# A change to a kernel

A Trainium2 kernel in raw Bass. Each change is traced through the code before it is run; then its result is given, and at the end why.

## The inputs

From the reference program:

~~~python
kernel_name = 'mk_vit_tower_d1_tok_img256_94b556'
~~~

The reference program's inputs, by name, type and shape:

~~~text
x: float32 [8, 3, 512, 512]
L0_tok_Wp: float32 [768, 256]
L0_tok_bp: float32 [256]
L0_tok_W1: float32 [2, 256]
L0_tok_b1: float32 [256]
L0_tok_W2: float32 [256, 256]
L0_tok_b2: float32 [256]
L0_attn_ln_gamma: float32 [256]
L0_attn_ln_beta: float32 [256]
L0_attn_W_qkv: float32 [768, 256]
L0_attn_W_gate: float32 [256, 256]
L0_attn_b_gate: float32 [256]
L0_attn_W_final: float32 [256, 256]
L0_attn_b_final: float32 [256]
L0_ffn_W1: float32 [256, 1024]
L0_ffn_b1: float32 [1024]
L0_ffn_Wg: float32 [1024, 8]
L0_ffn_bg: float32 [8]
L0_ffn_Wd: float32 [8, 1024, 256]
L0_ffn_bd: float32 [8, 256]
~~~

## The kernel

This version passes the check below. Parts that the changes do not touch are left out, as marked.

~~~python
from contextlib import ExitStack
import concourse.bass as bass
from concourse import mybir
F32 = mybir.dt.float32
F32R = mybir.dt.float32r
I32 = mybir.dt.int32
ALU = mybir.AluOpType
ACT = mybir.ActivationFunctionType
AX_X = mybir.AxisListType.X
P = 128
IMAGES = 8
TOKENS = 1024
TILES = TOKENS // P
ALL_TILES = IMAGES * TILES
D = 256
DC = D // P
KC = 3 * 16 * 16 // P
HALF = TOKENS // 2
HEADS, HD = 8, 32
GROUPS = HEADS // 4
STEPS = HEADS * TILES
HID = 1024
HC = HID // P
EXPERTS = 8
SLOTS = ALL_TILES + EXPERTS
GROUP = 2
SORT_GROUPS = SLOTS // GROUP
WD_BUFFERS = 4
WD_PIECES = 2 * EXPERTS
G_STEPS = STEPS // GROUPS
PR = 8
SR = 2
O_BANK, SPARE = 4, 6
EPS = 1e-5
SCALE = float(HD) ** -0.5
def vit_layer_kernel(nc, x, w_patch, pos_in, pos_w1, pos_w2, pos_bias, ln_gamma, ln_beta, w_qk, w_v,
                     w_gate, b_gate, w_final, b_final, w_ffn1, b_ffn1, w_router, b_router, w_down,
                     b_down, identity, pick_in, upper, rank, slot_start, column, token_id, out):
    xn_rows = nc.dram_tensor("xn_rows", (ALL_TILES * P, D), F32).ap()
    h_rows = nc.dram_tensor("h_rows", (ALL_TILES * P, D), F32).ap()
    h_view = h_rows.rearrange("(b t p) d -> b p t d", b=IMAGES, t=TILES)
    xn_view = xn_rows.rearrange("(b t p) d -> b p t d", b=IMAGES, t=TILES)
    out_rows = out.rearrange("b t d -> (b t) d")
    with ExitStack() as ctx:
        def sem(name):
            return ctx.enter_context(nc.semaphore(name))
        def tensor(stack, name, shape, dt=F32):
            return stack.enter_context(nc.sbuf_tensor(name, shape, dt))
        ps = ctx.enter_context(nc.psum_tensor("ps", [P, 8, 512], F32))
        ident = tensor(ctx, "ident", [P, P])
        wf1 = tensor(ctx, "wf1", [P, 2, DC, HID], F32R)
        bf1 = tensor(ctx, "bf1", [P, HC])
        ones = tensor(ctx, "ones", [P, P])
        logits = tensor(ctx, "logits", [P, ALL_TILES, EXPERTS])
        up = tensor(ctx, "up", [P, P])
        rnk = tensor(ctx, "rnk", [P, EXPERTS])
        brt = tensor(ctx, "brt", [P, EXPERTS])
        sst = tensor(ctx, "sst", [P, SLOTS])
        tid = tensor(ctx, "tid", [P, ALL_TILES])
        col = tensor(ctx, "col", [P, P])
        sa = ExitStack()
        wp = tensor(sa, "wp", [P, KC, D])
        wqk = tensor(sa, "wqk", [P, DC, 2 * D])
        wv = tensor(sa, "wv", [P, DC, D])
        wg = tensor(sa, "wg", [P, DC, D])
# ... lines 66 to 99 left out
        lt = tensor(rear, "lt", [P, 4, HALF])[:, 0, :]
        ht = tensor(rear, "ht", [P, HC, HALF])
        rear.close()
        posin = pr[0:3, 0, :]
        posw1 = pr[0:3, 1, 0:D]
        sa.close()
        sc = ExitStack()
        slot_prob = tensor(sc, "slot_prob", [P, SLOTS])
        slot_from = tensor(sc, "slot_from", [P, SLOTS], I32)
        slot_to = tensor(sc, "slot_to", [P, SLOTS], I32)
        slot_expert = tensor(sc, "slot_expert", [P, SLOTS], I32)
        wd = tensor(sc, "wd", [P, 2, EXPERTS, HC, D], F32R)
        bd = tensor(sc, "bd", [1, EXPERTS, D])
        sb = ExitStack()
        prob = tensor(sb, "prob", [P, ALL_TILES])
        place_i = tensor(sb, "place_i", [P, ALL_TILES], I32)
        low_f = tensor(sb, "low_f", [P, ALL_TILES])
        high_f = tensor(sb, "high_f", [P, ALL_TILES])
        row_hot = tensor(sb, "row_hot", [P, 2, 8, P])
        slot_val = tensor(sb, "slot_val", [P, 2, 8, 2, SLOTS])
        ee = tensor(sb, "ee", [P, ALL_TILES, EXPERTS])
        oh = tensor(sb, "oh", [P, ALL_TILES, EXPERTS])
        tot = tensor(sb, "tot", [P, ALL_TILES, EXPERTS])
        run = tensor(sb, "run", [P, ALL_TILES, EXPERTS])
        red = tensor(sb, "red", [P, 4, ALL_TILES])
        onesf = tensor(sb, "onesf", [P, ALL_TILES])
        cnt_i = tensor(sb, "cnt_i", [P, 2, EXPERTS], I32)
        cnt = tensor(sb, "cnt", [P, 3, EXPERTS])
        slot_f = tensor(sb, "slot_f", [P, 2, SLOTS])
        place_f = tensor(sb, "place_f", [P, ALL_TILES])
        low_i = tensor(sb, "low_i", [P, ALL_TILES], I32)
        wd_raw = tensor(sb, "wd_raw", [P, WD_BUFFERS, HC // 2, D])
        sb.close()
        idx = tensor(sc, "idx", [P, 2, GROUP], I32)
        xg = tensor(sc, "xg", [P, 2, GROUP, D])
        xgt = tensor(sc, "xgt", [P, 2, 2, DC, GROUP * P], F32R)
        hraw = tensor(sc, "hraw", [P, 2, GROUP * P])
        hg = tensor(sc, "hg", [P, 2, 2, HC, GROUP * P], F32R)
        back = tensor(sc, "back", [P, 2, GROUP], I32)
        pcol = tensor(sc, "pcol", [P, 2, GROUP])
        hr = tensor(sc, "hr", [P, 2, GROUP, D])
        sc.close()
        S = {}
        for name in ("consts setup pos_in pos_mm pos_relu pos_mm2 pos_done x_in0 x_in1 emb_mm emb_h "
                     "stats1 stats2 stats3 var1 var2 var3 eps1 eps2 eps3 rstd1 rstd2 rstd3 pow_ready "
                     "a_ready n_ready xn_ready tr_mm tr_read h_sum ha_ready qk_mm qk_hi qk_lo v_mm v_read "
                     "g_mm g_exp g_one g_ready stack0 stack1 score_mm max_done exp_done rinv_done vs_ready "
                     "pv_mm og_ready fin_mm fin_h h_out xn_out xt_mm xt_high xt_read ff_mm ff_act lg_mm lt_ready "
                     "lg2_mm lg_done bd_in wd_in0 wd_in1 wd_in2 wd_in3 wd_high wd_low chain r_exp r_oh r_mm slots_ready hot_ready val_ready sort_mm "
                     "idx_ready xg_in0 xg_in1 gt_mm gt_high gt_read wf1_high gf_mm gf_act hid_high hid_low "
                     "y_mm y_ready y_out0 y_out1 slots_in back_idx hr_in0 hr_in1 pcol_ready").split():
            S[name] = sem(name)
        def both(name):
            return S[name + "0"], S[name + "1"]
        x_in, stacked = both("x_in"), both("stack")
        xg_in, y_out, hr_in = (both(k) for k in ("xg_in", "y_out", "hr_in"))
        wd_in = [S[f"wd_in{i}"] for i in range(WD_BUFFERS)]
        FULL = 16 * GROUP
        def wd_piece(part, m):
            return wd[:, part].rearrange("p e k d -> p (e k) d")[:, bass.ds(m * (HC // 2), HC // 2), :]
        posr = nt
        posw2 = at[:, 0, 0:DC * D].rearrange("p (c d) -> p c d", c=DC)
        posbias = at[0:2, 1, 0:D]
        wf1_in = a[:].rearrange("p (c t) d -> p c (t d)", c=DC)
        N_CONSTS = 20
        def wait(eng, name, value):
            if not isinstance(value, int) or value > 0:
                eng.wait_ge(S[name] if isinstance(name, str) else name, value)
        def hold(eng, name, value):
            if not isinstance(value, int):
                value = eng.to_reg(value)
                eng.wait_ge(S["setup"], 1)
            wait(eng, name, value)
        def over_images(eng, body):
            body(0, 0, False, True)
            with eng.Fori(0, (IMAGES - 2) // 2) as j:
                body(j * 2 + 1, 1, True, True)
                body(j * 2 + 2, 0, True, True)
            body(IMAGES - 1, (IMAGES - 1) % 2, True, False)
        def over_groups(eng, body):
            body(0, 0)
            body(1, 1)
            with eng.Fori(1, SORT_GROUPS // 2) as j:
                body(j * 2, 0)
                body(j * 2 + 1, 1)
        def over_pairs(eng, count, body):
            body(0)
            with eng.Fori(1, count) as j:
                body(j)
        QK1_AT = {m: divmod(m, 2) for m in range(8)}
        EMBED_AT = {8 + m: divmod(m, 3) for m in range(24)}
        TURN_AT = {G_STEPS + 3 + j: j for j in range(8)}
# ... lines 192 to 194 left out
        NORM_AT = {2 + t: t for t in range(TILES)}
        INVERT_AT = {11 + 2 * q: q for q in range(8)}
        SCALE_AT = {4 * i + 4: i for i in range(15) if i != 7}
        WEIGH_AT = {k: [(i, j) for i in range(15) if i != 7 for j in range(4)
# ... lines 199 to 202 left out
        def _(sp):
            for dst, src in ((posin, pos_in), (posw1, pos_w1), (posw2, pos_w2), (posbias, pos_bias)):
                sp.dma_start(dst, src).then_inc(S["pos_in"], 16)
            for dst, src in ((wp[:], w_patch), (ident[:], identity), (vecs[:, 0, :], ln_gamma),
                             (vecs[:, 1, :], ln_beta), (vecs[:, 2, :], b_gate), (wqk[:], w_qk), (wv[:], w_v),
# ... lines 208 to 210 left out
                             (col[:], column)):
                sp.dma_start(dst, src).then_inc(S["consts"], 16)
            def load_tile(b, t):
                sp.dma_start(xt[:, t % 2], x[b, t]).then_inc(x_in[t % 2], 16)
            def load_rest(b):
                for t in range(2, TILES):
                    hold(sp, "emb_mm", b * TILES + t - 1)
                    load_tile(b, t)
            def load_stack(b, g):
                hold(sp, "qk_lo", b * 8 + 4 * (g + 1))
                hold(sp, "score_mm", b * STEPS + g * G_STEPS)
                for hh in range(4):
                    for r in range(3):
                        src = slice(32 * hh, 32 * hh + 32)
                        dst = slice(32 * r, 32 * r + 32)
                        sp.dma_start(stq[dst, hh, :].bitcast(F32), qk[src, 0, r % 2, :].bitcast(F32)
                                     ).then_inc(stacked[g], 16)
                        sp.dma_start(stk[dst, hh, :].bitcast(F32), qk[src, 1, r // 2, :].bitcast(F32)
                                     ).then_inc(stacked[g], 16)
# ... lines 230 to 232 left out
            def image(b, par, before, after):
                load_stack(b, 0)
                if after:
                    for t in range(2):
                        hold(sp, "emb_mm", b * TILES + 7 + t)
                        load_tile(b + 1, t)
                    load_rest(b + 1)
                load_stack(b, 1)
            over_images(sp, image)
            sp.wait_ge(S["lg_done"], 2 * IMAGES)
            sp.wait_ge(S["h_out"], 16 * IMAGES)
            sp.wait_ge(S["xn_out"], 16 * IMAGES)
            sp.dma_start(bd[:], b_down).then_inc(S["bd_in"], 16)
            def load_down(j):
                for i in range(WD_BUFFERS):
                    hold(sp, "wd_low", j * WD_BUFFERS + i + 1 - WD_BUFFERS)
                    sp.dma_start(wd_raw[:, i], w_down[j * WD_BUFFERS + i]).then_inc(wd_in[i], 16)
            over_pairs(sp, WD_PIECES // WD_BUFFERS, load_down)
            for i in range(2):
                sp.wait_ge(y_out[i], 16 * GROUP * (SORT_GROUPS // 2))
        @block.gpsimd
        def _(pool):
            nc.gpsimd.memset(half_neg[:], -0.5).then_inc(S["pow_ready"], 1)
            pool.wait_ge(S["pow_ready"], 1)
            def root(ln, b):
                hold(pool, f"var{ln}", b + 1)
                nc.gpsimd.tensor_scalar(vare[:, ln - 1], mv[:, ln - 1, :, 1], EPS, None, ALU.add
                                        ).then_inc(S[f"eps{ln}"], 1)
                wait(pool, f"eps{ln}", b + 1)
                nc.gpsimd.tensor_tensor(rstd[:, ln - 1], vare[:, ln - 1], half_neg[:], ALU.pow
                                        ).then_inc(S[f"rstd{ln}"], 1)
            def front(b, par):
                root(1, b)
                root(2, b)
                h = hres[:, par]
                hold(pool, "n_ready", b + 1)
                nc.gpsimd.tensor_tensor(h, h, a[:], ALU.add).then_inc(S["h_sum"], 1)
                wait(pool, "h_sum", b + 1)
                nc.gpsimd.tensor_tensor(h, h, bfin[:, None, :].broadcast_to([P, TILES, D]), ALU.add
                                        ).then_inc(S["ha_ready"], 1)
            def add_one(b):
                for j in range(4):
                    piece = gate[:, j // 2, (j % 2) * HALF:(j % 2 + 1) * HALF]
                    hold(pool, "g_exp", b * 4 + j + 1)
                    nc.gpsimd.tensor_scalar(piece, piece, 1.0, None, ALU.add).then_inc(S["g_one"], 1)
            def store_rear(b, par):
                hold(pool, "fin_h", b * 4 + 4)
                nc.gpsimd.dma_start(h_view[b], hres[:, par]).then_inc(S["h_out"], 16)
                hold(pool, "xn_ready", b + 1)
                nc.gpsimd.dma_start(xn_view[b], n[:]).then_inc(S["xn_out"], 16)
            front(0, 0)
            def image(b, par, before, after):
                if before:
                    root(3, b - 1)
                add_one(b)
                if before:
                    store_rear(b - 1, 1 - par)
                if after:
                    front(b + 1, 1 - par)
            over_images(pool, image)
            root(3, IMAGES - 1)
            store_rear(IMAGES - 1, (IMAGES - 1) % 2)
            def split_down(j):
                for i in range(WD_BUFFERS):
                    m = j * WD_BUFFERS + i
                    hold(pool, "wd_high", m + 1)
                    nc.gpsimd.tensor_tensor(wd_piece(1, m), wd_raw[:, i], wd_piece(0, m).bitcast(F32), ALU.subtract
                                            ).then_inc(S["wd_low"], 1)
            over_pairs(pool, WD_PIECES // WD_BUFFERS, split_down)
            pool.wait_ge(S["slots_in"], 1)
            pool.wait_ge(S["h_out"], 16 * IMAGES)
            pool.wait_ge(S["xn_out"], 16 * IMAGES)
            def gather_rows(g, i):
                hold(pool, "gt_mm", g * 2 - 2)
                hold(pool, hr_in[i], (g - i) * (FULL // 2))
                nc.gpsimd.tensor_copy(idx[:, i], slot_from[:, bass.ds(g * GROUP, GROUP)]).then_inc(S["idx_ready"], 1)
                hold(pool, "idx_ready", g + 1)
                for t in range(GROUP):
                    nc.gpsimd.indirect_dma_start(
                        xg[:, i, t, :], None, xn_rows,
                        bass.IndirectOffsetOnAxis(idx[:, i, t:t + 1], 0)).then_inc(xg_in[i], 16)
            def scatter_rows(g, i):
                hold(pool, "y_ready", g * 2 + 2)
                hold(pool, y_out[i], (g - i) * (FULL // 2))
                nc.gpsimd.tensor_copy(back[:, i], slot_to[:, bass.ds(g * GROUP, GROUP)]).then_inc(S["back_idx"], 1)
                hold(pool, "back_idx", g + 1)
                for t in range(GROUP):
                    nc.gpsimd.indirect_dma_start(
                        out_rows, bass.IndirectOffsetOnAxis(back[:, i, t:t + 1], 0), hr[:, i, t, :], None,
                        bounds_check=ALL_TILES * P - 1, oob_is_err=False).then_inc(y_out[i], 16)
            def gather_stream(g, i):
                hold(pool, y_out[i], (g - i) * (FULL // 2))
                for t in range(GROUP):
                    nc.gpsimd.indirect_dma_start(
                        hr[:, i, t, :], None, h_rows,
                        bass.IndirectOffsetOnAxis(idx[:, i, t:t + 1], 0)).then_inc(hr_in[i], 16)
            def turn(g, i):
                gather_rows(g + 1, 1 - i)
                scatter_rows(g - 2, i)
                gather_stream(g, i)
# ... lines 333 to 348 left out
        def _(pe):
            mm = nc.tensor.matmul
            def spare(j):
                return ps[:, SPARE + j % 2, :]
            pe.wait_ge(S["pos_in"], 16 * 4)
            for c in range(DC):
                for hf in range(2):
                    mm(ps[:, 2 * c + hf, :], posw1[:, c * P:(c + 1) * P], posin[:, hf * HALF:(hf + 1) * HALF],
                       start=True, stop=True).then_inc(S["pos_mm"], 1)
            pe.wait_ge(S["pos_relu"], 4)
            pe.wait_ge(S["setup"], 1)
            for t in range(TILES):
                o = ps[:, 4 + t // 2, (t % 2) * D:(t % 2 + 1) * D]
                for c in range(DC):
                    mm(o, posr[:, c, t * P:(t + 1) * P], posw2[:, c, :], start=(c == 0), stop=False, skip_group_check=True)
                mm(o, ones[0:2, :], posbias, start=False, stop=True, skip_group_check=True).then_inc(S["pos_mm2"], 1)
            pe.wait_ge(S["pos_done"], 4)
            def embed(b, t, part):
                if part == 0:
                    wait(pe, x_in[t % 2], b * 64 + 16 * (t // 2 + 1))
                    if t >= 2:
                        wait(pe, "emb_h", b * TILES + t - 1)
                for k in range(2 * part, 2 * part + 2):
                    last = mm(spare(t)[:, 0:D], xt[:, t % 2, k, :], wp[:, k, :], start=(k == 0), stop=(k == KC - 1))
                if part == 2:
                    last.then_inc(S["emb_mm"], 1)
            def turn(b, j):
                hf, w = j // 4, j % 4
                wait(pe, "n_ready", b + 1)
                if j >= 2:
                    wait(pe, "tr_read", b * 8 + j - 1)
                src, c = (n, a)[w // 2], w % 2
                for t in range(4):
                    last = nc.tensor.transpose(spare(j)[:, t * P:(t + 1) * P],
                                               src[:, 4 * hf + t, c * P:(c + 1) * P], ident[:])
                last.then_inc(S["tr_mm"], 1)
            def project(b, g, j, c):
                hf, w = j // 2, j % 2
                if j >= 2 and c == 0:
                    wait(pe, "qk_lo", b * 8 + 4 * g + j - 1)
                last = mm(spare(j), wqk[:, c, w * D + g * P:w * D + (g + 1) * P],
                          nt[:, c, hf * HALF:(hf + 1) * HALF], start=(c == 0), stop=(c == DC - 1))
                if c == DC - 1:
                    last.then_inc(S["qk_mm"], 1)
            def score(b, k):
                g, i, hh = k // G_STEPS, (k % G_STEPS) // 4, k % 4
                if k % G_STEPS == 0:
                    wait(pe, stacked[g], (b * 24 + 24) * 16)
                if k >= SR:
                    wait(pe, "exp_done", b * STEPS + k - SR + 1)
                for j in range(2):
                    last = mm(ps[:, 2 * (k % SR) + j, :], stq[:, hh, i * P:(i + 1) * P],
                              stk[:, hh, j * 512:(j + 1) * 512], start=True, stop=True)
                last.then_inc(S["score_mm"], 1)
# ... lines 403 to 425 left out
            def gates(b, c2, hf):
                for c in range(DC):
                    last = mm(spare(hf), wg[:, c, c2 * P:(c2 + 1) * P],
                              at[:, c, hf * HALF:(hf + 1) * HALF], start=(c == 0), stop=(c == DC - 1))
                last.then_inc(S["g_mm"], 1)
# ... lines 431 to 442 left out
            def norm_turn(b, exps):
                wait(pe, "xn_ready", b + 1)
                for j in range(4):
                    hf, c = j // 2, j % 2
                    if j % 2 == 0:
                        wait(pe, "exp_done", exps - 1 + j // 2)
                    for t in range(4):
                        last = nc.tensor.transpose(ps[:, j, t * P:(t + 1) * P],
                                                   n[:, 4 * hf + t, c * P:(c + 1) * P], ident[:])
                    last.then_inc(S["xt_mm"], 1)
            def hidden(b, hf, k, bank):
                half = slice(hf * HALF, (hf + 1) * HALF)
                for c in range(DC):
                    w_high, w_low = wf1[:, 0, c, k * P:(k + 1) * P], wf1[:, 1, c, k * P:(k + 1) * P]
                    mm(spare(bank), w_high, nt_high[:, c, half], start=(c == 0), stop=False)
                    mm(spare(bank), w_high, nt_low[:, c, half], start=False, stop=False)
                    last = mm(spare(bank), w_low, nt_high[:, c, half], start=False, stop=(c == DC - 1))
                last.then_inc(S["ff_mm"], 1)
            def partial_logits(b, hf, bank):
                wait(pe, "ff_act", b * 16 + 8 * hf + 8)
                for k in range(HC):
                    cg = 32 * (k % 4)
                    last = mm(spare(bank)[cg:cg + 32, :], wr[:, k, :], ht[:, k, :], start=(k < 4), stop=(k >= 4))
                last.then_inc(S["lg_mm"], 1)
            def turn_logits(b, hf, bank):
                wait(pe, "lt_ready", b * 2 + hf + 1)
                for t in range(4):
                    last = mm(spare(bank)[:, t * EXPERTS:(t + 1) * EXPERTS], lt[:, t * P:(t + 1) * P], pick[:],
                              start=True, stop=True)
                last.then_inc(S["lg2_mm"], 1)
            def router(b):
                for k in range(HC):
                    if k == 0:
                        wait(pe, "xt_read", b * 4 + 4)
                    if k >= 2:
                        wait(pe, "ff_act", b * 16 + k - 1)
                    hidden(b, 0, k, k)
                partial_logits(b, 0, 0)
                hidden(b, 1, 0, 1)
                turn_logits(b, 0, 0)
                for k in range(1, HC):
                    if k == 2:
                        wait(pe, "lg_done", b * 2 + 1)
                    else:
                        wait(pe, "ff_act", b * 16 + 8 + (k - 1 if k > 2 else 1))
                    hidden(b, 1, k, 1 if k == 1 else k)
# ... lines 489 to 501 left out
            def image(b, par, before, after):
# ... lines 503 to 517 left out
                for k in range(STEPS):
# ... lines 519 to 544 left out
                    if after and k in TURN_AT:
                        if before and TURN_AT[k] == 0:
                            wait(pe, "lg_done", b * 2)
                        turn(b + 1, TURN_AT[k])
                    if after and k in QK0_AT:
# ... lines 550 to 555 left out
            over_images(pe, image)
            for j in range(4):
                weigh(IMAGES - 1, 15, j)
            final(IMAGES - 1)
            pe.wait_ge(S["fin_h"], IMAGES * 4)
            norm_turn(IMAGES - 1, IMAGES * STEPS)
            router(IMAGES - 1)
            partial_logits(IMAGES - 1, 1, 0)
            turn_logits(IMAGES - 1, 1, 1)
            pe.wait_ge(S["r_oh"], 1)
            oh_flat = oh[:].rearrange("p t e -> p (t e)")
            mm(ps[:, 0, :], up[:], oh_flat, start=True, stop=True)
            mm(ps[:, 1, :], ones[:], oh_flat, start=True, stop=True).then_inc(S["r_mm"], 1)
            def sort(j, first, last):
                for i in range(2):
                    wait(pe, "val_ready", j * 2 + i + 1)
                    for t in range(8):
                        done = mm(ps[:, 2, 0:2 * SLOTS], row_hot[:, i, t, :], slot_val[:, i, t],
                                  start=(first and i == 0 and t == 0), stop=(last and i == 1 and t == 7),
                                  skip_group_check=True)
                    done.then_inc(S["sort_mm"], 1)
            SORT_PAIRS = ALL_TILES // 16
            sort(0, True, False)
            with pe.Fori(1, SORT_PAIRS - 1) as j:
                sort(j, False, False)
            sort(SORT_PAIRS - 1, False, True)
            pe.wait_ge(S["slots_ready"], 1)
            def turn_group(g, i):
                wait(pe, xg_in[i], (g - i) * (FULL // 2) + FULL)
                for c in range(DC):
                    wait(pe, "gt_read", g * 2 + c - 1)
                    for t in range(GROUP):
                        last = nc.tensor.transpose(ps[:, c, t * P:(t + 1) * P],
                                                   xg[:, i, t, c * P:(c + 1) * P], ident[:])
                    last.then_inc(S["gt_mm"], 1)
            def group_hidden(g, i):
                wait(pe, "gt_read", g * 2 + 2)
                for k in range(HC):
                    wait(pe, "gf_act", g * 8 + k - 3)
                    for c in range(DC):
                        for part, (w_part, x_part) in enumerate(((0, 0), (0, 1), (1, 0))):
                            last = mm(ps[:, 2 + k % 4, 0:GROUP * P], wf1[:, w_part, c, k * P:(k + 1) * P],
                                      xgt[:, i, x_part, c, :], start=(c == 0 and part == 0),
                                      stop=(c == DC - 1 and part == 2))
                    last.then_inc(S["gf_mm"], 1)
            def group_rows(g, i):
                wait(pe, "hid_low", g * 8 + 8)
                for t in range(GROUP):
                    wait(pe, "y_ready", g * 2 + t - 1)
                    e = pe.value_load(slot_expert[0:1, bass.ds(g * GROUP + t, 1)], min_val=0, max_val=EXPERTS - 1)
                    o = ps[:, 6 + t, 0:D]
                    for k in range(HC):
                        for h_part, w_part in ((0, 0), (0, 1), (1, 0)):
                            mm(o, hg[:, i, h_part, k, t * P:(t + 1) * P], wd[:, w_part, bass.ds(e, 1), k, :],
                               start=(k == 0 and h_part == w_part), stop=False)
                    mm(o, ones[0:1, :], bd[0:1, bass.ds(e, 1), :], start=False, stop=True).then_inc(S["y_mm"], 1)
            def stage(g, i):
                group_hidden(g, i)
                turn_group(g + 1, 1 - i)
                group_rows(g - 1, 1 - i)
            turn_group(0, 0)
            group_hidden(0, 0)
            turn_group(1, 1)
            pe.wait_ge(S["wd_low"], WD_PIECES)
            pe.wait_ge(S["bd_in"], 16)
            stage(1, 1)
            with pe.Fori(1, SORT_GROUPS // 2 - 1) as j:
                stage(j * 2, 0)
                stage(j * 2 + 1, 1)
            stage(SORT_GROUPS - 2, 0)
            group_hidden(SORT_GROUPS - 1, 1)
            group_rows(SORT_GROUPS - 2, 0)
            group_rows(SORT_GROUPS - 1, 1)
        @block.scalar
        def _(act):
            actv = nc.scalar.activation
            def spare(j):
                return ps[:, SPARE + j % 2, :]
            for j in range(4):
                act.wait_ge(S["pos_mm"], j + 1)
                actv(posr[:, j // 2, (j % 2) * HALF:(j % 2 + 1) * HALF], ps[:, j, :], ACT.Relu).then_inc(S["pos_relu"], 1)
            for j in range(4):
                act.wait_ge(S["pos_mm2"], 2 * j + 2)
                actv(posb[:, 2 * j:2 * j + 2, :].rearrange("p t d -> p (t d)"), ps[:, 4 + j, :], ACT.Identity
                     ).then_inc(S["pos_done"], 1)
            act.wait_ge(S["consts"], 16 * N_CONSTS)
            actv(wf1[:, 0], wf1_in, ACT.Identity).then_inc(S["wf1_high"], 1)
            def turned(b, j):
                hf, w = j // 4, j % 4
                wait(act, "tr_mm", b * 8 + j + 1)
                if w < 2:
                    actv(nt[:, w, hf * HALF:(hf + 1) * HALF], spare(j), ACT.Identity,
                         bias=beta[:, w:w + 1], scale=gamma[:, w:w + 1]).then_inc(S["tr_read"], 1)
                else:
                    actv(at[:, w - 2, hf * HALF:(hf + 1) * HALF], spare(j), ACT.Identity).then_inc(S["tr_read"], 1)
            def high(b, g, j):
                hf, w = j // 2, j % 2
                wait(act, "qk_mm", b * 8 + 4 * g + j + 1)
                if j == 0:
                    if g == 0:
                        wait(act, stacked[1], b * 24 * 16)
                    else:
                        wait(act, stacked[0], (b * 24 + 24) * 16)
                actv(qk[:, w, 0, hf * HALF:(hf + 1) * HALF], spare(j), ACT.Identity,
                     scale=(SCALE if w == 0 else 1.0)).then_inc(S["qk_hi"], 1)
            def gated_exp(b, c, hf):
                wait(act, "g_mm", b * 4 + 2 * c + hf + 1)
                actv(gate[:, c, hf * HALF:(hf + 1) * HALF], spare(hf), ACT.Exp,
                     bias=nbgate[:, c:c + 1], scale=-1.0).then_inc(S["g_exp"], 1)
            def router(b):
                for j in range(4):
                    wait(act, "xt_mm", b * 4 + j + 1)
                    actv(nt_high[:, j % 2, (j // 2) * HALF:(j // 2 + 1) * HALF], ps[:, j, :], ACT.Identity).then_inc(S["xt_high"], 1)
                for hf in range(2):
                    for k in range(HC):
                        bank = 1 if hf == 1 and k == 0 else k
                        wait(act, "ff_mm", b * 16 + 8 * hf + k + 1)
                        if hf == 1:
                            wait(act, "lg_mm", b * 2 + 1)
                        actv(ht[:, k, :], spare(bank), ACT.Gelu, bias=bf1[:, k:k + 1]).then_inc(S["ff_act"], 1)
            for j in range(8):
                turned(0, j)
            for j in range(4):
                high(0, 0, j)
            def image(b, par, before, after):
                for j in range(4):
                    wait(act, "v_mm", b * 4 + j + 1)
                    wait(act, "vs_ready", b * 16)
                    actv(v[:, 2 * j:2 * j + 2, :].rearrange("p t d -> p (t d)"), spare(j), ACT.Identity
                         ).then_inc(S["v_read"], 1)
                if before:
                    wait(act, "fin_mm", b * 4)
                for j in range(4):
                    gated_exp(b, j // 2, j % 2)
                for k in range(STEPS):
                    if k == G_STEPS and before:
                        router(b - 1)
                    wait(act, "max_done", b * STEPS + k + 1)
                    if before and k == G_STEPS + 2:
                        wait(act, "lg2_mm", b * 2)
                    if before and k == G_STEPS + 4:
                        wait(act, "lg_mm", b * 2)
                    if k >= PR:
                        wait(act, "pv_mm", b * 16 + (k - PR) // 4 + 1)
                    actv(pr[:, k % PR, :], ps[:, 2 * (k % SR):2 * (k % SR) + 2, :].rearrange("p a n -> p (a n)"),
                         ACT.Exp, bias=nmax[:, k % 16:k % 16 + 1], accum_out=rsum[:, k % 16:k % 16 + 1]
                         ).then_inc(S["exp_done"], 1)
                    if after and k in TURN_AT:
                        turned(b + 1, TURN_AT[k])
                    if k in QK1_AT and QK1_AT[k][1] == 1:
                        high(b, 1, QK1_AT[k][0])
                    if after and k in QK0_AT and QK0_AT[k][1] == 1:
                        high(b + 1, 0, QK0_AT[k][0])
            over_images(act, image)
            router(IMAGES - 1)
            act.wait_ge(S["r_exp"], 1)
            actv(ee[:], ee[:], ACT.Exp).then_inc(S["r_exp"], 1)
            def high_down(j):
                for i in range(WD_BUFFERS):
                    wait(act, wd_in[i], j * 16 + 16)
                    actv(wd_piece(0, j * WD_BUFFERS + i), wd_raw[:, i], ACT.Identity).then_inc(S["wd_high"], 1)
            over_pairs(act, WD_PIECES // WD_BUFFERS, high_down)
            def group_hidden(g, i):
                for c in range(DC):
                    wait(act, "gt_mm", g * 2 + c + 1)
                    actv(xgt[:, i, 0, c, :], ps[:, c, 0:GROUP * P], ACT.Identity).then_inc(S["gt_high"], 1)
                for k in range(HC):
                    wait(act, "gf_mm", g * 8 + k + 1)
                    wait(act, "hid_low", g * 8 + k - 1)
                    actv(hraw[:, k % 2, :], ps[:, 2 + k % 4, 0:GROUP * P], ACT.Gelu, bias=bf1[:, k:k + 1]
                         ).then_inc(S["gf_act"], 1)
            over_groups(act, group_hidden)
        @block.vector
        def _(dve):
            V = nc.vector
            def spare(j):
                return ps[:, SPARE + j % 2, :]
            V.memset(ones[:], 1.0).then_inc(S["setup"], 1)
            dve.wait_ge(S["consts"], 16 * N_CONSTS)
            V.tensor_scalar(nbgate[:], bgate, -1.0, None, ALU.mult).then_inc(S["setup"], 1)
            dve.wait_ge(S["setup"], 2)
            dve.wait_ge(S["wf1_high"], 1)
            V.tensor_tensor(wf1[:, 1], wf1_in, wf1[:, 0].bitcast(F32), ALU.subtract
                            ).then_inc(S["setup"], 1)
            def stats(src, b, ln):
                for t in range(TILES):
                    last = V.bn_stats(bst[:, ln - 1, t, :], src[:, t, :])
                last.then_inc(S[f"stats{ln}"], 1)
                hold(dve, f"stats{ln}", b + 1)
                for t in range(TILES):
                    last = V.bn_aggr(mv[:, ln - 1, t, :], bst[:, ln - 1, t, :])
                last.then_inc(S[f"var{ln}"], 1)
            def normalise(dst, src, b, ln, done):
                hold(dve, f"rstd{ln}", b + 1)
                for t in range(TILES):
                    last = V.tensor_scalar(dst[:, t, :], src[:, t, :], mv[:, ln - 1, t, 0:1],
                                           rstd[:, ln - 1, t:t + 1], ALU.subtract, ALU.mult)
                last.then_inc(S[done], 1)
            def embedded(b, par, t):
                wait(dve, "emb_mm", b * TILES + t + 1)
                if t == 0:
                    wait(dve, "h_out", b * 16 - 16)
                V.tensor_tensor(hres[:, par, t, :], spare(t)[:, 0:D], posb[:, t, :], ALU.add).then_inc(S["emb_h"], 1)
            def norm_1(b, par):
                wait(dve, "emb_h", b * TILES + TILES)
                stats(hres[:, par], b, 1)
                normalise(a, hres[:, par], b, 1, "a_ready")
            def stats_2(b):
                wait(dve, "a_ready", b + 1)
                stats(a, b, 2)
            def norm_2(b, before):
                if before:
                    wait(dve, "xn_out", b * 16 - 16)
                    wait(dve, "xt_mm", b * 4 - 4)
                normalise(n, a, b, 2, "n_ready")
            def low(b, g, j):
                hf, w = j // 2, j % 2
                wait(dve, "qk_hi", b * 8 + 4 * g + j + 1)
                V.scalar_tensor_tensor(
                    qk[:, w, 1, hf * HALF:(hf + 1) * HALF], spare(j), SCALE if w == 0 else 1.0,
                    qk[:, w, 0, hf * HALF:(hf + 1) * HALF].bitcast(F32), ALU.mult, ALU.subtract
                ).then_inc(S["qk_lo"], 1)
            def scale_v(b, gi):
                g, i = gi // TILES, gi % TILES
                col = (4 * gi) % 16
                wait(dve, "exp_done", b * STEPS + 4 * gi + 4)
                V.reciprocal(rinv[:, gi % 2, :], rsum[:, col:col + 4]).then_inc(S["rinv_done"], 1)
                wait(dve, "rinv_done", b * 16 + gi + 1)
                wait(dve, "pv_mm", b * 16 + gi - 1)
                V.tensor_tensor(vs[:, gi % 2], v[:, i, g * P:(g + 1) * P].rearrange("p (a d) -> p a d", a=4),
                                rinv[:, gi % 2, :, None].broadcast_to([P, 4, HD]), ALU.mult).then_inc(S["vs_ready"], 1)
            def invert(b, c, q):
                if q % 4 == 0:
                    wait(dve, "g_one", b * 4 + 2 * c + q // 4 + 1)
                piece = gate[:, c, q * P:(q + 1) * P]
                V.reciprocal(piece, piece).then_inc(S["g_ready"], 1)
            def gated(b, g):
                wait(dve, "pv_mm", b * 16 + 8 * (g + 1))
                wait(dve, "g_ready", b * 16 + 8 * (g + 1))
                for j in range(2):
                    piece = gate[:, g, j * 512:(j + 1) * 512]
                    V.tensor_tensor(piece, ps[:, O_BANK + j, :], piece, ALU.mult).then_inc(S["og_ready"], 1)
            def added(b, par):
                h = hres[:, par].rearrange("p t d -> p (t d)")
                wait(dve, "ha_ready", b + 1)
                for j in range(4):
                    wait(dve, "fin_mm", b * 4 + j + 1)
                    V.tensor_tensor(h[:, j * 512:(j + 1) * 512], h[:, j * 512:(j + 1) * 512], spare(j), ALU.add
                                    ).then_inc(S["fin_h"], 1)
            def stats_3(b, par):
                wait(dve, "fin_h", b * 4 + 4)
                stats(hres[:, par], b, 3)
            def norm_3(b, par, t):
                if t == 0:
                    wait(dve, "tr_mm", b * 8 + 16 if not isinstance(b, int) or b < IMAGES - 1 else b * 8 + 8)
                    hold(dve, "rstd3", b + 1)
                last = V.tensor_scalar(n[:, t, :], hres[:, par, t, :], mv[:, 2, t, 0:1], rstd[:, 2, t:t + 1],
                                       ALU.subtract, ALU.mult)
                if t == TILES - 1:
                    last.then_inc(S["xn_ready"], 1)
            def low_norm(b):
                for j in range(4):
                    piece = slice((j // 2) * HALF, (j // 2 + 1) * HALF)
                    wait(dve, "xt_high", b * 4 + j + 1)
                    V.tensor_tensor(nt_low[:, j % 2, piece], ps[:, j, :], nt_high[:, j % 2, piece].bitcast(F32), ALU.subtract
                                    ).then_inc(S["xt_read"], 1)
            def logit_sums(b, hf):
                wait(dve, "lg_mm", b * 2 + hf + 1)
                if hf == 1:
                    wait(dve, "lg2_mm", b * 2 + 1)
                V.tensor_copy(lt, spare(0)).then_inc(S["lt_ready"], 1)
            def keep_logits(b, hf):
                wait(dve, "lg2_mm", b * 2 + hf + 1)
                V.tensor_copy(logits[:, bass.ds(b * TILES + 4 * hf, 4), :],
                              spare(hf)[:, 0:4 * EXPERTS].rearrange("p (t e) -> p t e", e=EXPERTS)
                              ).then_inc(S["lg_done"], 1)
            for t in range(TILES):
                embedded(0, 0, t)
# ... lines 834 to 838 left out
            def image(b, par, before, after):
# ... lines 840 to 844 left out
                for k in range(STEPS):
# ... lines 846 to 862 left out
                    V.reduce_max(nmax[:, k % 16:k % 16 + 1],
                                 ps[:, 2 * (k % SR):2 * (k % SR) + 2, :].rearrange("p a n -> p (a n)"),
                                 AX_X, negate=True).then_inc(S["max_done"], 1)
                    if before and k == G_STEPS:
                        logit_sums(b - 1, 1)
# ... lines 868 to 895 left out
            def link(ins):
                links[0] += 1
                ins.then_inc(S["chain"], 1)
                dve.wait_ge(S["chain"], links[0])
            wide = [P, ALL_TILES, EXPERTS]
            dve.wait_ge(S["lg_done"], 2 * IMAGES)
            dve.wait_ge(S["h_out"], 16 * IMAGES)
            dve.wait_ge(S["xn_out"], 16 * IMAGES)
            link(V.tensor_tensor(logits[:], logits[:], brt[:, None, :].broadcast_to(wide), ALU.add))
            link(V.reduce_max(red[:, 0, :], logits[:], AX_X))
            V.tensor_tensor(ee[:], logits[:], red[:, 0, :, None].broadcast_to(wide), ALU.subtract).then_inc(S["r_exp"], 1)
            link(V.memset(onesf[:], 1.0))
            dve.wait_ge(S["r_exp"], 2)
            link(V.reduce_max(red[:, 1, :], ee[:], AX_X))
            link(V.tensor_tensor(oh[:], ee[:], red[:, 1, :, None].broadcast_to(wide), ALU.is_ge))
            link(V.tensor_tensor(oh[:], oh[:], rnk[:, None, :].broadcast_to(wide), ALU.mult))
            link(V.reduce_max(red[:, 3, :], oh[:], AX_X))
            V.tensor_tensor(oh[:], oh[:], red[:, 3, :, None].broadcast_to(wide), ALU.is_equal).then_inc(S["r_oh"], 1)
            link(V.reduce_sum(red[:, 2, :], ee[:], AX_X))
            link(V.reciprocal(red[:, 2, :], red[:, 2, :]))
            link(V.tensor_tensor(prob[:], red[:, 1, :], red[:, 2, :], ALU.mult))
            dve.wait_ge(S["r_mm"], 1)
            link(V.tensor_copy(tot[:].rearrange("p t e -> p (t e)"), ps[:, 1, :]))
            for e in range(EXPERTS):
# ... lines 920 to 935 left out
            def select(j):
                for i in range(2):
                    tiles = bass.ds(j * 16 + 8 * i, 8)
                    def each(src, width):
                        return src[:, tiles, None].broadcast_to([P, 8, width])
                    wait(dve, "sort_mm", j * 2 + i - 1)
                    V.tensor_tensor(slot_val[:, i, :, 1, :], sst[:, None, :].broadcast_to([P, 8, SLOTS]),
                                    each(high_f, SLOTS), ALU.is_equal).then_inc(S["hot_ready"], 1)
                    V.tensor_tensor(row_hot[:, i], col[:, None, :].broadcast_to([P, 8, P]),
                                    each(low_f, P), ALU.is_equal)
                    wait(dve, "hot_ready", j * 2 + i + 1)
                    V.tensor_tensor(slot_val[:, i, :, 0, :], slot_val[:, i, :, 1, :], each(tid, SLOTS), ALU.mult)
                    V.tensor_tensor(slot_val[:, i, :, 1, :], slot_val[:, i, :, 1, :], each(prob, SLOTS), ALU.mult
                                    ).then_inc(S["val_ready"], 1)
            over_pairs(dve, ALL_TILES // 16, select)
            for e in range(EXPERTS):
                link(V.scalar_tensor_tensor(slot_f[:, (e + 1) % 2, :], sst[:], cnt[:, 1, e:e + 1], slot_f[:, e % 2, :],
                                            ALU.is_ge, ALU.add))
            V.tensor_scalar(slot_expert[:], slot_f[:, EXPERTS % 2, :], float(EXPERTS - 1), None, ALU.min).then_inc(S["slots_ready"], 1)
            dve.wait_ge(S["sort_mm"], ALL_TILES // 8)
            V.tensor_scalar(slot_to[:], ps[:, 2, 0:SLOTS], float(ALL_TILES * P), None, ALU.add)
            V.tensor_scalar(slot_from[:], ps[:, 2, 0:SLOTS], float(ALL_TILES * P), float(ALL_TILES * P - 1),
                            ALU.add, ALU.min)
            V.tensor_copy(slot_prob[:], ps[:, 2, SLOTS:2 * SLOTS]).then_inc(S["slots_in"], 1)
            def turned_rows(g, i):
                for c in range(DC):
                    wait(dve, "gt_high", g * 2 + c + 1)
                    V.tensor_tensor(xgt[:, i, 1, c, :], ps[:, c, 0:GROUP * P], xgt[:, i, 0, c, :].bitcast(F32), ALU.subtract
                                    ).then_inc(S["gt_read"], 1)
            def split_hidden(g, i):
                wait(dve, "y_mm", g * 2 - 2)
                for k in range(HC):
                    high_part, low_part = hg[:, i, 0, k, :], hg[:, i, 1, k, :]
                    wait(dve, "gf_act", g * 8 + k + 1)
                    V.tensor_copy(high_part, hraw[:, k % 2, :]).then_inc(S["hid_high"], 1)
                    wait(dve, "hid_high", g * 8 + k + 1)
                    V.tensor_tensor(low_part, hraw[:, k % 2, :], high_part.bitcast(F32), ALU.subtract
                                    ).then_inc(S["hid_low"], 1)
            def expert_rows(g, i):
                V.tensor_copy(pcol[:, i], slot_prob[:, bass.ds(g * GROUP, GROUP)]).then_inc(S["pcol_ready"], 1)
                wait(dve, "pcol_ready", g + 1)
                wait(dve, hr_in[i], (g - i) * (FULL // 2) + FULL)
                for t in range(GROUP):
                    wait(dve, "y_mm", g * 2 + t + 1)
                    V.scalar_tensor_tensor(hr[:, i, t, :], ps[:, 6 + t, 0:D], pcol[:, i, t:t + 1], hr[:, i, t, :],
                                           ALU.mult, ALU.add).then_inc(S["y_ready"], 1)
            def stage(g, i):
                split_hidden(g, i)
                turned_rows(g + 1, 1 - i)
                expert_rows(g - 1, 1 - i)
            turned_rows(0, 0)
            split_hidden(0, 0)
            turned_rows(1, 1)
            stage(1, 1)
            with dve.Fori(1, SORT_GROUPS // 2 - 1) as j:
                stage(j * 2, 0)
                stage(j * 2 + 1, 1)
            stage(SORT_GROUPS - 2, 0)
            split_hidden(SORT_GROUPS - 1, 1)
            expert_rows(SORT_GROUPS - 2, 0)
            expert_rows(SORT_GROUPS - 1, 1)
def kernel(**inputs):
    import numpy as np
    import concourse.bacc as bacc
    from concourse.bass_utils import run_bass_kernel_spmd
    c = np.ascontiguousarray
    def chunked(w):
        return c(w.reshape(-1, P, w.shape[-1]).transpose(1, 0, 2))
# ... lines 1004 to 1008 left out
    pos_in = np.stack([np.repeat(grid, 32), np.tile(grid, 32), np.ones(TOKENS, f32)])
    w_qkv = a["L0_attn_W_qkv"].T
    router = np.concatenate([a["L0_ffn_Wg"], np.zeros((HID, 32 - EXPERTS), f32)], 1)
    pick = np.tile(np.concatenate([np.eye(EXPERTS, dtype=f32), np.zeros((32 - EXPERTS, EXPERTS), f32)]), (4, 1))
    rank = np.tile((EXPERTS - np.arange(EXPERTS, dtype=f32)), (P, 1))
    tid = (np.arange(ALL_TILES)[None, :] * P + np.arange(P)[:, None] - ALL_TILES * P).astype(f32)
    arrays = {
        "x_in": x,
        "w_patch": chunked(a["L0_tok_Wp"]),
        "pos_in": c(pos_in),
        "pos_w1": c(np.concatenate([a["L0_tok_W1"], a["L0_tok_b1"][None]], 0)),
        "pos_w2": chunked(a["L0_tok_W2"]),
        "pos_bias": c(np.stack([a["L0_tok_b2"], a["L0_tok_bp"]])),
        "ln_gamma": c(a["L0_attn_ln_gamma"].reshape(DC, P).T),
        "ln_beta": c(a["L0_attn_ln_beta"].reshape(DC, P).T),
        "w_qk": chunked(w_qkv[:, :2 * D]),
        "w_v": chunked(w_qkv[:, 2 * D:]),
        "w_gate": chunked(a["L0_attn_W_gate"].T),
        "b_gate": c(a["L0_attn_b_gate"].reshape(DC, P).T),
        "w_final": chunked(a["L0_attn_W_final"].T),
        "b_final": c(np.tile(a["L0_attn_b_final"], (P, 1))),
        "w_ffn1": chunked(a["L0_ffn_W1"]),
        "b_ffn1": c(a["L0_ffn_b1"].reshape(HC, P).T),
        "w_router": chunked(router),
        "b_router": c(np.tile(a["L0_ffn_bg"], (P, 1))),
        "w_down": c(a["L0_ffn_Wd"].reshape(WD_PIECES, HC // 2, P, D).transpose(0, 2, 1, 3)),
        "b_down": c(a["L0_ffn_bd"][None]),
        "identity": np.eye(P, dtype=f32),
        "pick_in": pick,
        "upper": np.triu(np.ones((P, P), f32), 1),
        "rank": c(rank),
        "slot_start": c(np.tile(np.arange(SLOTS, dtype=f32) * P, (P, 1))),
        "column": c(np.tile(np.arange(P, dtype=f32), (P, 1))),
        "token_id": c(tid),
    }
    nc = bacc.Bacc("TRN2", target_bir_lowering=False, num_devices=1)
    aps = [nc.dram_tensor(k, v.shape, mybir.dt.from_np(v.dtype), kind="ExternalInput").ap() for k, v in arrays.items()]
    aps.append(nc.dram_tensor("out", (IMAGES, TOKENS, D), F32, kind="ExternalOutput").ap())
    vit_layer_kernel(nc, *aps)
# ... lines 1048 to 1050 left out
~~~

## The check

Each version is built for the chip and then run in the instruction-level simulator with its race detector on. The run must end, and the outputs must be finite and agree with the reference within bounds. A version can fail by a data race, a semaphore race, a deadlock, NaN or inf, wrong values, a read of memory that it has not written, or a refusal by the build. The simulator fills memory that was never written with NaN and refuses most reads of bytes that still belong to an earlier tile. The race detector takes semaphore waits and drains, with what follows from them, as order. Queue order serves between TensorE's matmuls and transposes, except in the row-tile case below; on another engine it does not order a compute instruction's write after an earlier compute instruction's read, whatever the distance. It also counts as data races, when nothing orders them, two engines on one PSUM bank and 32-partition quadrant, reads included; two matmuls from different row tiles of one tiling mode into one bank and quadrant; and two Pool instructions in which different Q7 cores both read or both write the same 16 partitions, the cores being counted from each operand's start partition. A wait on an engine's compute instruction covers its earlier compute instructions. Most reads of SBUF or PSUM bytes last written under another tensor's name are refused, padding included.

## Change 1, to the kernel above

~~~diff
--- before.py
+++ after.py
@@ -50,7 +50,7 @@
         ident = tensor(ctx, "ident", [P, P])
         wf1 = tensor(ctx, "wf1", [P, 2, DC, HID], F32R)
         bf1 = tensor(ctx, "bf1", [P, HC])
-        ones = tensor(ctx, "ones", [P, P])
+        ones = tensor(ctx, "ones", [P, P], F32R)
         logits = tensor(ctx, "logits", [P, ALL_TILES, EXPERTS])
         up = tensor(ctx, "up", [P, P])
         rnk = tensor(ctx, "rnk", [P, EXPERTS])
@@ -109,7 +109,7 @@
         slot_to = tensor(sc, "slot_to", [P, SLOTS], I32)
         slot_expert = tensor(sc, "slot_expert", [P, SLOTS], I32)
         wd = tensor(sc, "wd", [P, 2, EXPERTS, HC, D], F32R)
-        bd = tensor(sc, "bd", [1, EXPERTS, D])
+        bd = tensor(sc, "bd", [2, EXPERTS, D], F32R)
         sb = ExitStack()
         prob = tensor(sb, "prob", [P, ALL_TILES])
         place_i = tensor(sb, "place_i", [P, ALL_TILES], I32)
@@ -128,6 +128,8 @@
         slot_f = tensor(sb, "slot_f", [P, 2, SLOTS])
         place_f = tensor(sb, "place_f", [P, ALL_TILES])
         low_i = tensor(sb, "low_i", [P, ALL_TILES], I32)
+        bd_raw = tensor(sb, "bd_raw", [EXPERTS, D])
+        bd_parts = tensor(sb, "bd_parts", [EXPERTS, 2, D], F32R)
         wd_raw = tensor(sb, "wd_raw", [P, WD_BUFFERS, HC // 2, D])
         sb.close()
         idx = tensor(sc, "idx", [P, 2, GROUP], I32)
@@ -145,7 +147,7 @@
                      "a_ready n_ready xn_ready tr_mm tr_read h_sum ha_ready qk_mm qk_hi qk_lo v_mm v_read "
                      "g_mm g_exp g_one g_ready stack0 stack1 score_mm max_done exp_done rinv_done vs_ready "
                      "pv_mm og_ready fin_mm fin_h h_out xn_out xt_mm xt_high xt_read ff_mm ff_act lg_mm lt_ready "
-                     "lg2_mm lg_done bd_in wd_in0 wd_in1 wd_in2 wd_in3 wd_high wd_low chain r_exp r_oh r_mm slots_ready hot_ready val_ready sort_mm "
+                     "lg2_mm lg_done bd_raw_in bd_high bd_low bd_in wd_in0 wd_in1 wd_in2 wd_in3 wd_high wd_low chain r_exp r_oh r_mm slots_ready hot_ready val_ready sort_mm "
                      "idx_ready xg_in0 xg_in1 gt_mm gt_high gt_read wf1_high gf_mm gf_act hid_high hid_low "
                      "y_mm y_ready y_out0 y_out1 slots_in back_idx hr_in0 hr_in1 pcol_ready").split():
             S[name] = sem(name)
@@ -242,12 +244,17 @@
             sp.wait_ge(S["lg_done"], 2 * IMAGES)
             sp.wait_ge(S["h_out"], 16 * IMAGES)
             sp.wait_ge(S["xn_out"], 16 * IMAGES)
-            sp.dma_start(bd[:], b_down).then_inc(S["bd_in"], 16)
+            sp.dma_start(bd_raw[:], b_down).then_inc(S["bd_raw_in"], 16)
             def load_down(j):
                 for i in range(WD_BUFFERS):
                     hold(sp, "wd_low", j * WD_BUFFERS + i + 1 - WD_BUFFERS)
                     sp.dma_start(wd_raw[:, i], w_down[j * WD_BUFFERS + i]).then_inc(wd_in[i], 16)
             over_pairs(sp, WD_PIECES // WD_BUFFERS, load_down)
+            sp.wait_ge(S["bd_low"], 1)
+            for part in range(2):
+                for e in range(EXPERTS):
+                    sp.dma_start(bd[part:part + 1, e, :].bitcast(F32), bd_parts[e:e + 1, part, :].bitcast(F32)
+                                 ).then_inc(S["bd_in"], 16)
             for i in range(2):
                 sp.wait_ge(y_out[i], 16 * GROUP * (SORT_GROUPS // 2))
         @block.gpsimd
@@ -292,6 +299,9 @@
             over_images(pool, image)
             root(3, IMAGES - 1)
             store_rear(IMAGES - 1, (IMAGES - 1) % 2)
+            pool.wait_ge(S["bd_high"], 1)
+            nc.gpsimd.tensor_tensor(bd_parts[:, 1], bd_raw[:], bd_parts[:, 0].bitcast(F32), ALU.subtract
+                                    ).then_inc(S["bd_low"], 1)
             def split_down(j):
                 for i in range(WD_BUFFERS):
                     m = j * WD_BUFFERS + i
@@ -361,7 +371,7 @@
                 o = ps[:, 4 + t // 2, (t % 2) * D:(t % 2 + 1) * D]
                 for c in range(DC):
                     mm(o, posr[:, c, t * P:(t + 1) * P], posw2[:, c, :], start=(c == 0), stop=False, skip_group_check=True)
-                mm(o, ones[0:2, :], posbias, start=False, stop=True, skip_group_check=True).then_inc(S["pos_mm2"], 1)
+                mm(o, ones[0:2, :].bitcast(F32), posbias, start=False, stop=True, skip_group_check=True).then_inc(S["pos_mm2"], 1)
             pe.wait_ge(S["pos_done"], 4)
             def embed(b, t, part):
                 if part == 0:
@@ -565,7 +575,7 @@
             pe.wait_ge(S["r_oh"], 1)
             oh_flat = oh[:].rearrange("p t e -> p (t e)")
             mm(ps[:, 0, :], up[:], oh_flat, start=True, stop=True)
-            mm(ps[:, 1, :], ones[:], oh_flat, start=True, stop=True).then_inc(S["r_mm"], 1)
+            mm(ps[:, 1, :], ones[:].bitcast(F32), oh_flat, start=True, stop=True).then_inc(S["r_mm"], 1)
             def sort(j, first, last):
                 for i in range(2):
                     wait(pe, "val_ready", j * 2 + i + 1)
@@ -608,7 +618,7 @@
                         for h_part, w_part in ((0, 0), (0, 1), (1, 0)):
                             mm(o, hg[:, i, h_part, k, t * P:(t + 1) * P], wd[:, w_part, bass.ds(e, 1), k, :],
                                start=(k == 0 and h_part == w_part), stop=False)
-                    mm(o, ones[0:1, :], bd[0:1, bass.ds(e, 1), :], start=False, stop=True).then_inc(S["y_mm"], 1)
+                    mm(o, ones[0:2, :], bd[:, bass.ds(e, 1), :], start=False, stop=True).then_inc(S["y_mm"], 1)
             def stage(g, i):
                 group_hidden(g, i)
                 turn_group(g + 1, 1 - i)
@@ -617,7 +627,7 @@
             group_hidden(0, 0)
             turn_group(1, 1)
             pe.wait_ge(S["wd_low"], WD_PIECES)
-            pe.wait_ge(S["bd_in"], 16)
+            pe.wait_ge(S["bd_in"], 16 * 2 * EXPERTS)
             stage(1, 1)
             with pe.Fori(1, SORT_GROUPS // 2 - 1) as j:
                 stage(j * 2, 0)
@@ -710,6 +720,8 @@
             router(IMAGES - 1)
             act.wait_ge(S["r_exp"], 1)
             actv(ee[:], ee[:], ACT.Exp).then_inc(S["r_exp"], 1)
+            act.wait_ge(S["bd_raw_in"], 16)
+            actv(bd_parts[:, 0], bd_raw[:], ACT.Identity).then_inc(S["bd_high"], 1)
             def high_down(j):
                 for i in range(WD_BUFFERS):
                     wait(act, wd_in[i], j * 16 + 16)
@@ -730,7 +742,7 @@
             V = nc.vector
             def spare(j):
                 return ps[:, SPARE + j % 2, :]
-            V.memset(ones[:], 1.0).then_inc(S["setup"], 1)
+            V.memset(ones[:].bitcast(F32), 1.0).then_inc(S["setup"], 1)
             dve.wait_ge(S["consts"], 16 * N_CONSTS)
             V.tensor_scalar(nbgate[:], bgate, -1.0, None, ALU.mult).then_inc(S["setup"], 1)
             dve.wait_ge(S["setup"], 2)
@@ -984,6 +996,7 @@
                 turned_rows(g + 1, 1 - i)
                 expert_rows(g - 1, 1 - i)
             turned_rows(0, 0)
+            dve.wait_ge(S["bd_in"], 16 * 2 * EXPERTS)
             split_hidden(0, 0)
             turned_rows(1, 1)
             stage(1, 1)
@@ -1032,7 +1045,7 @@
         "w_router": chunked(router),
         "b_router": c(np.tile(a["L0_ffn_bg"], (P, 1))),
         "w_down": c(a["L0_ffn_Wd"].reshape(WD_PIECES, HC // 2, P, D).transpose(0, 2, 1, 3)),
-        "b_down": c(a["L0_ffn_bd"][None]),
+        "b_down": c(a["L0_ffn_bd"]),
         "identity": np.eye(P, dtype=f32),
         "pick_in": pick,
         "upper": np.triu(np.ones((P, P), f32), 1),
~~~

### Trace

1. Hunks, in order.
   - `ones` becomes F32R, still `[P, P]`.
   - `bd` becomes `[2, EXPERTS, D]` F32R.
   - `bd_raw` `[8, 256]` and `bd_parts` `[8, 2, 256]` F32R enter the `sb` stack before `wd_raw`.
   - Semaphores `bd_raw_in`, `bd_high` and `bd_low` are added.
   - SP loads `bd_raw`, and after the `load_down` loops copies 16 rows into `bd`, each adding 16 to `bd_in`.
   - Pool subtracts into `bd_parts[:, 1]` before `split_down`.
   - PE: two fp32 matmuls bitcast `ones`, the bias matmul uses two rows, and the `bd_in` wait becomes `16 * 2 * EXPERTS`.
   - Act writes `bd_parts[:, 0]`.
   - The DVE memset is bitcast, and a DVE wait on `bd_in` is added before `split_hidden(0, 0)`.
   - Host `b_down` becomes `(8, 256)`.

2. `ones` users. The positional bias matmul reads `ones[0:2, :].bitcast(F32)` against `posbias`, which comes from `at`. The router matmul reads `ones[:].bitcast(F32)` against fp32 `oh`. The group bias reads F32R `ones[0:2, :]` against F32R `bd`, so each pair agrees in width and kind. The memset writes all 128x128 words as 1.0 under the name `ones`, and `setup` is waited on by PE before its first read. Does fp32r demand a rounded producer? The value 1.0 is exact under any rounding, and `stq` is already written through a `bitcast(F32)` DMA, though that writer is a DMA and not a memset. The Trainium skill does not say whether a builder checks the producer's dtype. Nothing printed shows a refusal; this remains a small uncertainty. Parts of `final` and `values` are left out, so a use of `ones` there cannot be judged.

3. Space and layout, bytes per partition, offsets from the `sb` base.
   - Four 256-byte tensors end at 1024, `row_hot` (8192) at 9216, `slot_val` (2*8*2*72*4 = 9216) at 18432.
   - `ee`, `oh`, `tot`, `run` (2048 each) end at 26624, `red` at 27648, `onesf` at 27904, `cnt_i` at 27968, `cnt` at 28064, `slot_f` at 28640, `place_f` at 28896, `low_i` at 29152.
   - `bd_raw` is 29152..30176, `bd_parts` 30176..32224, `wd_raw` 32224..48608.
   - After `sb.close()`: `idx` ends at 16, `xg` at 4128, `xgt` at 12320, `hraw` at 14368, `hg` at 47136, `back` at 47152, `pcol` at 47184, `hr` at 51296.
   The peak of `sc` is set by `hr` at 51296 and not by `wd_raw`; the old `wd_raw` ended at 45536. `bd` keeps 8*256*4 = 8192 bytes per partition. The peak does not grow.

4. Do the new tensors collide with `hg`? Yes in bytes: `bd_raw` and the first part of `bd_parts` lie in `hg[:, 0, 1]` (22560..30752), the rest in `hg[:, 1, 0]`. The only writer of `hg` is DVE in `split_hidden`. The readers to protect are Act (`bd_high`), Pool (`bd_low`) and the 16 DMAs. DVE has `dve.wait_ge(S["bd_in"], 16 * 2 * EXPERTS)` = 256. Sixteen DMAs times 16 is 256, so the wait passes only when every DMA has landed, and each was issued after `sp.wait_ge(S["bd_low"], 1)`, which follows `bd_high`. Both engine reads and all DMA reads are covered. `turned_rows(0, 0)` runs before that wait and writes only `xgt`, ending at 12320, below `bd_raw`. Act's early `hraw` writes end at 14368.

5. `wd_raw` moved up 3072 bytes. Buffer 3 is now 44512..48608 and covers `back`, `pcol` and the first 1408 bytes of `hr`, which the old place did not. Is that ordered?
   - `hr` is written by gathers that need `idx`. Pool runs all of `split_down` first, then `gather_rows` copies `idx` and does `hold(pool, "idx_ready", g + 1)`. That wait on Pool's own instruction covers the earlier subtractions. Act's reads of `wd_raw` precede them through `wd_high`, and the DMA writes precede those through `wd_in`.
   - `back` is a Pool write; it also comes behind an `idx_ready` wait.
   - `pcol` is a DVE write after `turned_rows`, whose `gt_high` follows `gt_mm`, `xg_in` and the gather, itself issued behind `idx_ready`. The same path orders `hg` writes after `wd_raw`.
   The Pool prologue is left out, but a gather through `idx` cannot come validly before that index copy. Ordered on the printed lines.

6. New bytes against the front phase. SP loads `bd_raw` only after `lg_done` 16, `h_out` 128 and `xn_out` 128, the same gate as `wd_raw`, which previously began at 29152. Act writes `bd_parts[:, 0]` after `bd_raw_in`, therefore behind the same gate; Pool writes part 1 after `bd_high`. The `bd` DMAs come later still. In the DVE router chain, `slot_f`, `place_f` and `low_i` end at 29152, so no live sibling overlaps.

7. Who writes before reading? `bd_raw` receives `(8, 256)` in full. Act writes the 256 words of part 0 in eight partitions, and Pool those of part 1. For part 0, e = 0 copies `bd_parts[0:1, 0]` to `bd[0:1, 0]`; the middle trip part 0, e = 7 copies partition 7; the last, part 1, e = 7, goes from `bd_parts[7:8, 1]` to `bd[1:2, 7]`. Shapes are `[1, 256]` on both sides. All of `bd` is written under its own name before PE's wait for 256. Bitcasts on both sides avoid a cast, which the Trainium skill's DMA page reserves for SWDGE.

8. Operand rules. Act and Pool work on partitions 0..7 in SBUF, with no PSUM for Pool. The Pool subtract has the form of `split_down`. In the bias matmul K = 2, lhsT is `[2, 128]` and the moving operand `[2, 1, 256]`; both start at partition 0, and the output is 256 columns in bank 6 or 7. It remains the closing instruction with `stop=True`, so `y_mm` still marks each group. The sum is high + low times 1.0, which equals the bias to within the split.

9. Deadlock. Act needs `r_exp` 1 (DVE, which waits only on router work) and `bd_raw_in` (SP, before its loop). Pool needs `bd_high`, then splits. SP's last `load_down` trip needs `wd_low` up to 12, supplied by Act and Pool; then `bd_low` is already 1. `bd_in` reaches 256 with no dependence on DVE's group stages. DVE stopped at `bd_in` may hold Act at `hid_low` for k = 2, but SP, Act's `high_down` and Pool's `split_down` are already past or independent of it. No cycle.

10. Semaphores. `bd_raw_in`, `bd_high` and `bd_low` each have one increment and an exact wait. `bd_in` is waited only at its full 256, so a partial mix of completions cannot meet it.

11. Weighing. The riskiest new accesses are DVE's `hg` writes over `bd_raw` and `bd_parts`, closed by the added `dve.wait_ge(S["bd_in"], 16 * 2 * EXPERTS)`; next is `hr` over `wd_raw`, closed by `hold(pool, "idx_ready", g + 1)`. No fault follows from the printed lines. The residual doubt is a builder rule on the fp32 memset that feeds an fp32r matmul, or an unseen use of `ones`. The forecast is that this version passes.

Verdict before the run: it passes the check (chance of passing: 82 in 100).

### Result

The version passed the check.

## Why change 1 passed

A near version failed with a data race:

~~~text
RaceCondition: Single-core race (core 0)
WRITE(hg) without proper synchronization with prior op READ(bd_parts) that updates bd_in to 16, but this WRITE only waited on bd_in >= 0. The prior op is SDMA packets on HWDGE queue of SP (qSPDynamicHW) engines 0,1,2,3,4,5,6,7,8,9,10,11,12,13,14,15 (#489 on engine 0).
Prior Instruction I-554 :  SP DMACopy wait:S[bd_low]>=1 out=[dt.float32@bd_set:[[2048, 1], [16, 16], [1, 16]]] in=[dt.float32@bd_parts_set:[[512, 1], [16, 16], [1, 16]]] queue=qSPDynamicHW mode=Copy oob_is_err=True cce_op=AluOpType.bypass single_packet=False ant_dge_precooked=False  update:S[bd_in]+=16
[cut]
~~~

From that version to this one:

~~~diff
--- before.py
+++ after.py
@@ -997,4 +997,5 @@
                 expert_rows(g - 1, 1 - i)
             turned_rows(0, 0)
+            dve.wait_ge(S["bd_in"], 16 * 2 * EXPERTS)
             split_hidden(0, 0)
             turned_rows(1, 1)
~~~

`bd_raw` and `bd_parts` are closed with the `sb` stack, so later tensors reuse their bytes. Counted from the `sb` base, `bd_parts` is 30176..32224 and `hg` is 14368..47136. DVE's writes in `split_hidden` therefore land on bytes that SP's 16 DMAs into `bd` still read. `dve.wait_ge(S["bd_in"], 16 * 2 * EXPERTS)` keeps this right. 16 DMAs of 16 make 256, and each is issued after `bd_low`, which follows `bd_high`. The engine reads are thus covered as well.

The near version differs by that line alone. Its message names `WRITE(hg)` against `READ(bd_parts)`, and says the write "only waited on bd_in >= 0". The prior instruction is I-554, the SP DMA that brings `bd_in` to 16, so it is the first copy (part 0, e = 0), reading 30176..31200. The writer's id is not printed. It is likely the low part of k = 7 in `split_hidden(0, 0)`, at 29728..30752.

PE's own wait for 256 does not help, because it stands after `group_hidden(0, 0)`, while that split needs only `gf_act`. That the detector takes semaphore waits as order comes from the check's text. The Trainium skill's DMA page adds that only the full count means all data landed. No run on a chip is shown.

The trace in hindsight. The forecast was right. Step 4 decided it: it found `hg` over `bd_raw` and `bd_parts` and closed both with the DVE wait for 256, which the near version's race confirms for `bd_parts`. The overlaps that steps 3 to 5 find recount correctly.

Step 9 has one false phrase: DVE "waits only on router work" before `r_exp`. The code also waits there on `h_out` and `xn_out` at 128 each. Pool's stores supply both before its `bd_high` wait, so there is still no cycle.

The result settles step 2's doubts in the simulator: the build accepted the fp32 memset that feeds an F32R matmul, and no left-out use of `ones` broke. Step 5 leaned partly on Pool's left-out prologue.

To carry over. When a staging tensor is added to a stack that is closed and reused, lay out the bytes and check that each writer of a later tensor on those bytes is ordered, itself or through other engines, after every engine instruction and DMA that uses the staging bytes, as here by a wait for the full completion count of the DMAs. A wait on the engine that consumes the copied result need not order that writer.
